# A change to a kernel

A Trainium2 kernel in raw Bass. Each change is traced through the code before it is run; then its result is given, and at the end why.

## The inputs

The reference program's inputs, by name, type and shape:

~~~text
x: float32 [64, 32, 256]
ctx_1024: float32 [64, 257, 256]
L0_xattn_Wk: float32 [256, 256]
L0_xattn_Wv: float32 [256, 256]
L0_xattn_bv: float32 [256]
L0_xattn_Wq: float32 [256, 256]
L0_xattn_bq: float32 [256]
L0_xattn_Wo: float32 [256, 256]
L0_xattn_bo: float32 [256]
L0_attn_w_qkv: float32 [256, 3072]
L0_attn_w_gate: float32 [256, 1024]
L0_attn_w_out: float32 [1024, 256]
L0_ffn_gate_w: float32 [8, 256]
L0_ffn_w1: float32 [8, 1024, 256]
L0_ffn_w2: float32 [8, 256, 1024]
L0_ffn_w3: float32 [8, 1024, 256]
~~~

## The kernel

This version passes the check below. Parts that the changes do not touch are left out, as marked.

~~~python
from contextlib import ExitStack
import numpy as np
import concourse.bass as bass
from concourse import mybir
F32 = mybir.dt.float32
F32R = mybir.dt.float32r
I32 = mybir.dt.int32
U32 = mybir.dt.uint32
ALU = mybir.AluOpType
ACT = mybir.ActivationFunctionType
AX = mybir.AxisListType
P = 128
B, T, D = 64, 32, 256
S = 257
DC = D // P
BT = P // T
NT = B // BT
KC = S // P
H, HD = 16, 64
HF = H * HD
FC = HF // P
E, HID = 8, 1024
HC = HID // P
TOP = 2
SLOT_TILES = (TOP * NT * P + E * (P - 1)) // P
SLOTS = SLOT_TILES * P
MAXT = NT
LN_EPS = 1e-5
DEN_EPS = 1e-6
C_ID = 0
C_MASK = C_ID + P
C_TWOS = C_MASK + T
C_LOW = C_TWOS + P
C_ONES = C_LOW + P
C_BATCH = C_ONES + P
C_IOTA = C_BATCH + BT
C_STEP = C_IOTA + E
C_TILE = C_STEP + MAXT
C_I128 = C_TILE + SLOT_TILES
# ... lines 40 to 46 stand in the diff
    c[:, C_ID:C_ID + P] = p[:, None] == p[None, :]
    c[:, C_MASK:C_MASK + T] = p[:, None] % T <= np.arange(T)[None, :]
    c[:, C_TWOS:C_TWOS + P] = 2.0 * (p[:, None] // T == p[None, :] // T)
    c[:, C_LOW:C_LOW + P] = p[:, None] < p[None, :]
    c[:, C_ONES:C_ONES + P] = 1.0
    c[:, C_BATCH:C_BATCH + BT] = p[:, None] // T == np.arange(BT)[None, :]
    c[:, C_IOTA:C_IOTA + E] = np.arange(E)
    c[:, C_STEP:C_STEP + MAXT] = P * np.arange(MAXT)
    c[:, C_TILE:C_TILE + SLOT_TILES] = np.arange(SLOT_TILES)
    c[:, C_I128:C_I128 + P] = p[None, :]
# ... lines 57 to 62 stand in the diff
        return
    eng.wait_ge(sem, value)
def skewed(eng, step, first, lo, hi, last):
    for t in range(first, lo):
        step(t, t % 2)
    with eng.Fori(0, (hi - lo) // 2) as i:
        for u in range(2):
            step(lo + 2 * i + u, (lo + u) % 2)
    for t in range(hi, last):
        step(t, t % 2)
def valid(t, n):
    return not isinstance(t, int) or 0 <= t < n
# ... lines 75 to 77 left out
def build(nc, ctx, a, out):
    BASE = 16512
    TOP_ADDR = 229344
    EXP_BYTES = 2 * DC * HID * 4
    W13_AT = TOP_ADDR - E * EXP_BYTES
    EARLY = 2
    LATE_AT = W13_AT + EARLY * EXP_BYTES
    slab = ctx.enter_context(nc.sbuf_tensor("slab", [P, (TOP_ADDR - BASE) // 4], F32))
    at = {"low": BASE, "late": LATE_AT}
    def place(name, shape, dtype=F32, where="low"):
        n = 4
        for d in shape[1:]:
            n *= d
        t = nc.alloc_sbuf_tensor_at(name, shape, dtype, offset=at[where])
        at[where] += (n + 31) // 32 * 32
        return t
    con = place("con", [P, C_END])
    bn6 = [place(f"bn6_{i}", [P, NT, 6]) for i in range(3)]
# ... lines 96 to 98 left out
    sq = place("sq", [P, NT])
    eps = place("eps", [P, 1])
    tile_e = place("tile_e", [P, SLOT_TILES], I32)
    slot_row = place("slot_row", [P, SLOT_TILES], I32)
    slot_w = place("slot_w", [P, SLOT_TILES])
    experts_at = at["low"]
    x_all = place("x_all", [P, NT, D])
    gw = place("gw", [P, DC, E])
# ... lines 107 to 110 left out
    ident = con[:, C_ID:C_ID + P]
    ones = con[:, C_ONES:C_ONES + P]
# ... lines 113 to 132 left out
    bias = place("bias", [P, D])
# ... lines 134 to 138 left out
    rs = place("rs", [P, 2, 1])
# ... lines 140 to 149 left out
    att = place("att", [P, 2, FC, 2, T], where="late")
    den = place("den", [P, 2, FC * 2 * T], where="late")
    neg = place("neg", [P, 2, 512], where="late")
    ex = place("ex", [P, 2, 512], where="late")
# ... lines 154 to 201 stand in the diff
    w_hi = place("w_hi", [P, 6, PC], F32R)
    w_lo = place("w_lo", [P, 6, PC], F32R)
# ... lines 204 to 212 left out
    ps = ctx.enter_context(nc.psum_tensor("ps", [P, 8, 512], F32))
    xn_d = nc.dram_tensor("xn_d", ((NT + 1) * P, D), F32, kind="Internal").ap()
    def sem(name):
        return ctx.enter_context(nc.semaphore(name))
    l_con, l_wx, l_wo, l_z = (sem(n) for n in ("l_con", "l_wx", "l_wo", "l_z"))
    XQ = 4
# ... lines 219 to 222 left out
    l_w13 = sem("l_w13")
    s_st, s_var, s_part, s_sqrt, s_rstd, s_bvb, s_mm, s_ev, s_zero, s_split_hi, s_split_lo = (
        sem(n) for n in ("s_st", "s_var", "s_part", "s_sqrt", "s_rstd", "s_bvb", "s_mm", "s_ev", "s_zero", "s_split_hi", "s_split_lo"))
    (x_ln, x_tr, x_xnT, x_qk, x_qkT, x_sc, x_max, x_nmax, x_exp, x_plast, x_pt, x_pT, x_pv, x_norm, x_ct, x_cT,
     x_out, x_bias, x_x1, x_bn) = (sem("x_" + n) for n in (
         "ln", "tr", "xnT", "qk", "qkT", "sc", "max", "nmax", "exp", "plast", "pt", "pT", "pv", "norm", "ct", "cT",
         "out", "bias", "x1", "bn"))
    (a_ln, a_tr, a_hi, a_lo, a_qk, a_neg, a_e, a_qku, a_gt, a_gtu, a_v, a_vu, a_sc, a_att, a_den, a_de, a_rec, a_norm,
     a_num, a_o, a_y, a_x2, a_bn) = (sem("a_" + n) for n in (
# ... lines 232 to 241 stand in the diff
         "xs", "xtr", "xh", "xl", "up", "dn", "uhi", "ulo", "dhi", "dlo", "silu", "h", "t", "hh", "hl",
         "y", "st"))
    f_w2 = [sem("f_w2a"), sem("f_w2b")]
# ... lines 245 to 247 left out
    def _(sp):
        for buf, name in ((wq, "Wq"), (wk, "Wk"), (wv, "Wv"), (wo, "WoT")):
            sp.dma_start(buf[:, :, :], a[name].rearrange("(c p) n -> p c n", p=P)).then_inc(l_wx, 16)
# ... lines 251 to 268 left out
        sp.dma_start(w_out[:, :, :], a["w_out"].rearrange("(c p) n -> p c n", p=P)).then_inc(l_wo, 16)
        sp.dma_start(gw[:, :, :], a["gate"].rearrange("(c p) n -> p c n", p=P)).then_inc(l_wo, 16)
# ... lines 271 to 274 left out
                load(X_LO + 2 * i + u, u)
        for t in range(X_HI, NT):
# ... lines 277 to 300 stand in the diff
                wait(sp, f_dlo, 2 * (t - 1) + c + 1)
                sp.dma_start(w2_sb[:, c * HC // 2:(c + 1) * HC // 2, :].rearrange("p c d -> p (c d)"),
                             a["w2"][bass.ds(e, 1), :, c * HC // 2 * D:(c + 1) * HC // 2 * D].rearrange("e p n -> (e p) n")).then_inc(f_w2[c], 16)
        sp.wait_ge(r_done, 1)
# ... lines 305 to 307 left out
        sp.wait_ge(f_st, 16 * SLOT_TILES)
    @block.gpsimd
    def _(pool):
# ... lines 311 to 317 left out
        with pool.Fori(0, NT // 2) as i:
            for p in range(2):
# ... lines 320 to 322 left out
                pool.tensor_tensor(row, row, bias[:, :], ALU.add).then_inc(x_bias, 1)
                pool.wait_ge(l_stage[p], 16 * i + 16)
                pool.tensor_copy(hi_all[:, bass.ds(t * SW, SW)], stage[:, p, :]).then_inc(s_split_hi, 1)
# ... lines 326 to 340 stand in the diff
            pool.wait_ge(f_y, t + 1)
            wait(pool, f_st, 16 * t)
            pool.indirect_dma_start(out, bass.IndirectOffsetOnAxis(slot_row[:, t:t + 1], 0), y_sb[:, :], None,
                                    compute_op=ALU.add).then_inc(f_st, 16)
# ... lines 345 to 350 left out
    def _(pe):
# ... lines 352 to 357 left out
        for dc in range(DC):
# ... lines 359 to 362 left out
        for dc in range(DC):
# ... lines 364 to 367 left out
        for dc in range(DC):
# ... lines 369 to 377 left out
        def tr(t, p):
# ... lines 379 to 451 left out
        NR = NT // 2
# ... lines 453 to 462 left out
        def across(bank, f):
            for half in range(2):
                cols = slice(f + half * P, f + (half + 1) * P)
                for dc in range(DC):
                    m = mm3(ps[:, bank, half * 2 * P:(half + 1) * 2 * P], wa_hi[:, dc, cols], wa_lo[:, dc, cols],
                            xT_hi[:, dc, :], xT_lo[:, dc, :], dc == 0, dc == DC - 1)
# ... lines 469 to 481 stand in the diff
            for j in range(2):
                n = 2 * s + j
# ... lines 484 to 489 left out
        def a_scores(r, s):
            wait(pe, a_qku, 8 * r + 8)
            wait(pe, a_o, 8 * r)
            for c in range(FC):
                for b in range(BT):
                    tok = slice(s * P + b * T, s * P + (b + 1) * T)
                    for h in range(2):
                        rows = slice(h * HD, (h + 1) * HD)
# ... lines 498 to 507 left out
        def a_nums(r, s):
            wait(pe, a_norm, 2 * r + s + 1)
# ... lines 510 to 515 stand in the diff
                        rows = slice(b * T, (b + 1) * T)
                        m = pe.matmul(ps[h * HD:(h + 1) * HD, 4 + b, (s * FC + c) * T:(s * FC + c + 1) * T],
                                      v_sb[rows, s, (2 * c + h) * HD:(2 * c + h + 1) * HD], att[rows, s, c, h, :],
                                      start=True, stop=True, tile_position=(b * T, h * HD))
            m.then_inc(a_num, 1)
        def a_proj(r, u, s):
# ... lines 522 to 524 left out
            rows = slice(s * P, (s + 1) * P)
            for c in range(FC):
                m = mm3(ps[:, 6, s * D:(s + 1) * D], goh[:, c, rows], gol[:, u, c, rows], w_out_hi[:, c, :], w_out_lo[:, c, :],
# ... lines 528 to 533 stand in the diff
                wait(pe, a_lo, r + 1)
                a_qks(r, range(0, 2))
# ... lines 536 to 543 stand in the diff
                if now:
                    a_values(r, s)
            a_trs(r + 1)
# ... lines 547 to 585 stand in the diff
            wait(pe, f_xs, 16 * (t + 1))
            wait(pe, f_xl, t)
            for dc in range(DC):
# ... lines 589 to 602 left out
        def down(t):
# ... lines 604 to 607 left out
            for c in range(HC):
                half_ = c // (HC // 2)
# ... lines 610 to 637 left out
    def _(act):
# ... lines 639 to 646 left out
        def deviation(n):
            act.wait_ge(s_var, n + 1)
            act.activation(rstd[n][:, :], rstd[n][:, :], ACT.Sqrt, bias=eps[:, 0:1]).then_inc(s_sqrt, 1)
# ... lines 650 to 692 left out
        NR = NT // 2
# ... lines 694 to 699 left out
        def elu_parts(r, ns):
            for n in ns:
                wait(act, a_qk, 8 * r + n + 1)
                wait(act, a_e, 8 * r + n - 1)
                act.activation(neg[:, n % 2, :], ps[:, n % 4, :], ACT.Relu, scale=-1.0).then_inc(a_neg, 1)
                wait(act, a_neg, 8 * r + n + 1)
                wait(act, a_qku, 8 * r + n - 1)
                act.activation(ex[:, n % 2, :], neg[:, n % 2, :], ACT.Exp, scale=-1.0).then_inc(a_e, 1)
# ... lines 708 to 716 left out
        def gated_hi(r, u, s):
            wait(act, a_o, 8 * r + 4 * s + 4)
            wait(act, a_y, r)
            rows = slice(s * P, (s + 1) * P)
            for k in range(2):
                cs = slice(4 * k, 4 * k + 4)
                act.activation(goh[:, cs, rows], goT[:, u, cs, rows], ACT.Copy).then_inc(a_gh, 1)
        def den_ev(r):
# ... lines 725 to 738 stand in the diff
                    act.activation(goT[:, u, 2 * n:2 * n + 2, :].rearrange("p c n -> p (c n)"), ps[:, n, :], ACT.Tanh,
                                   scale=0.5).then_inc(a_gtu, 1)
            for s in range(2):
                if before:
                    gated_hi(r - 1, 1 - u, s)
                if now:
                    for j in range(2):
                        wait(act, a_v, 4 * r + 2 * s + j + 1)
                        wait(act, a_num, 2 * (r - 1) + s + 1)
                        act.activation(v_sb[:, s, j * 512:(j + 1) * 512], ps[:, 2 * s + j, :], ACT.Copy).then_inc(a_vu, 1)
# ... lines 749 to 765 stand in the diff
            for c in cs:
                wait(act, f_up, 4 * (t - 1) + c + 1)
                act.activation(w_hi[:, c, :].rearrange("p (c n) -> p c n", c=DC),
                               w13[:, bass.ds(e, 1), c % 2, :, c // 2 * 512:(c // 2 + 1) * 512].rearrange("p a c n -> p (a c) n"),
                               ACT.Copy).then_inc(f_uhi, 1)
# ... lines 771 to 801 left out
        def expert(t):
            return act.value_load(tile_e[0:1, bass.ds(t, 1)], min_val=0, max_val=E - 1) if valid(t, SLOT_TILES) else None
        def fstep(t):
# ... lines 805 to 809 left out
            x_hi(t + 1)
            up_hi(t + 1, (3,), e)
# ... lines 812 to 818 stand in the diff
        x_hi(0)
# ... lines 820 to 826 left out
    def _(dve):
        def row(t):
            return x_all[:, bass.ds(t, 1), :].rearrange("p a d -> p (a d)")
        def stats_of(t, n, done):
            dve.bn_stats(bn6[n][:, bass.ds(t, 1), :].rearrange("p a d -> p (a d)"), row(t)).then_inc(done, 1)
        def variance(n, done):
            even, odd = (lambda k: bn6[n][:, :, k]), (lambda k: bn6[n][:, :, 3 + k])
            dve.wait_ge(done, NT)
            dve.tensor_tensor(mean[n][:, :], even(1), odd(1), ALU.add).then_inc(s_part, 1)
            dve.tensor_tensor(half[:, :], even(1), odd(1), ALU.subtract).then_inc(s_part, 1)
            dve.tensor_tensor(rstd[n][:, :], even(2), odd(2), ALU.add).then_inc(s_part, 1)
            dve.wait_ge(s_part, 7 * n + 3)
            dve.tensor_scalar(mean[n][:, :], mean[n][:, :], 0.5, None, ALU.mult).then_inc(s_part, 1)
            dve.tensor_scalar(half[:, :], half[:, :], 0.5, None, ALU.mult).then_inc(s_part, 1)
            dve.wait_ge(s_part, 7 * n + 5)
            dve.tensor_tensor(sq[:, :], half[:, :], half[:, :], ALU.mult).then_inc(s_part, 1)
            dve.tensor_scalar(rstd[n][:, :], rstd[n][:, :], 1.0 / D, None, ALU.mult).then_inc(s_part, 1)
            dve.wait_ge(s_part, 7 * n + 7)
            dve.tensor_tensor(rstd[n][:, :], rstd[n][:, :], sq[:, :], ALU.add).then_inc(s_var, 1)
            dve.wait_ge(s_sqrt, n + 1)
            dve.reciprocal(rstd[n][:, :], rstd[n][:, :]).then_inc(s_rstd, 1)
            dve.wait_ge(s_rstd, n + 1)
        def normed(dst, t, n, done):
            dve.tensor_scalar(dst, row(t), mean[n][:, bass.ds(t, 1)], rstd[n][:, bass.ds(t, 1)],
                              ALU.subtract, ALU.mult).then_inc(done, 1)
# ... lines 852 to 861 left out
        def ln(t, p):
# ... lines 863 to 905 left out
        NR = NT // 2
# ... lines 907 to 924 left out
        def elu(r, n):
# ... lines 926 to 929 left out
            dst = kT if n % 2 else qT
            dve.scalar_tensor_tensor(dst[:, n // 2 * 2:n // 2 * 2 + 2, :].rearrange("p c n -> p (c n)"), ps[:, n % 4, :], 0.0,
                                     ex[:, n % 2, :], ALU.max, ALU.add).then_inc(a_qku, 1)
        def recip(r, k):
            if not valid(r, NR):
                return
# ... lines 936 to 946 stand in the diff
                g = goT[:, u, :, s * P + b * T:s * P + (b + 1) * T]
                num = ps[:, 4 + b, s * FC * T:(s + 1) * FC * T].rearrange("p (c t) -> p c t", t=T)
                dve.scalar_tensor_tensor(g, g, 1.0, num, ALU.add, ALU.mult).then_inc(a_o, 1)
        def pair(t, n):
            return t[:, 2 * n:2 * n + 2, :].rearrange("p c n -> p (c n)")
        def gated_lo(r, u, s):
            rows = slice(s * P, (s + 1) * P)
            for k in range(2):
                cs = slice(4 * k, 4 * k + 4)
                wait(dve, a_gh, 4 * r + 2 * s + k + 1)
                dve.tensor_tensor(gol[:, u, cs, rows], goT[:, u, cs, rows], goh[:, cs, rows].bitcast(F32),
                                  ALU.subtract).then_inc(a_gl, 1)
        def w_out_lows():
            for n in range(4):
                dve.wait_ge(a_wh, n + 1)
                dve.tensor_tensor(pair(w_out_lo, n), pair(w_out, n), pair(goh, n).bitcast(F32),
                                  ALU.subtract).then_inc(a_wl, 1)
        def x2(r):
# ... lines 965 to 970 stand in the diff
                masks(r - 1)
            elu(r, 0)
# ... lines 973 to 979 stand in the diff
            elu(r, 5)
            elu(r, 6)
# ... lines 982 to 1006 stand in the diff
                return
            for c in cs:
                wait(dve, f_uhi, 4 * t + c + 1)
                dve.tensor_tensor(w_lo[:, c, :].rearrange("p (c n) -> p c n", c=DC),
                                  w13[:, bass.ds(e, 1), c % 2, :, c // 2 * 512:(c // 2 + 1) * 512].rearrange("p a c n -> p (a c) n"),
# ... lines 1012 to 1069 stand in the diff
            cur = 1 - cur
        end = tiles[cur]
        link(dve.tensor_tensor(cmp2[:, :, :], con[:, C_TILE:C_TILE + SLOT_TILES].rearrange("p (t a) -> p t a", a=1).to_broadcast([P, SLOT_TILES, E]),
# ... lines 1073 to 1113 stand in the diff
            for c in range(2):
                wait(dve, f_dhi, 2 * t + c + 1)
                src = w2_sb[:, c * HC // 2:(c + 1) * HC // 2, :].rearrange("p c d -> p (c d)")
                dve.tensor_tensor(w_lo[:, 4 + c, :], src, w_hi[:, 4 + c, :].bitcast(F32), ALU.subtract).then_inc(f_dlo, 1)
# ... lines 1118 to 1136 left out
        def fstep(t):
# ... lines 1138 to 1141 left out
            up_lo(t + 1, (2,), e)
            x_lo(t + 1)
            up_lo(t + 1, (3,), e)
# ... lines 1145 to 1150 stand in the diff
            fstep(t)
        for t in range(SLOT_TILES - 1, SLOT_TILES + 1):
# ... lines 1153 to 1186 left out
~~~

## The check

Each version is built for the chip and then run in the instruction-level simulator with its race detector on. The run must end, and the outputs must be finite and agree with the reference within bounds. A version can fail by a data race, a semaphore race, a deadlock, NaN or inf, wrong values, a read of memory that it has not written, or a refusal by the build. The simulator fills memory that was never written with NaN and refuses most reads of bytes that still belong to an earlier tile.

## Change 1, to the kernel above

~~~diff
--- before.py
+++ after.py
@@ -40,7 +40,10 @@
 C_ID1 = C_I128 + P
 C_SPARE1 = C_ID1 + NT
 C_EPS2 = C_SPARE1 + 1
-C_END = C_EPS2 + 1
+C_OWNER = C_EPS2 + 1
+C_LOCAL = C_OWNER + E
+C_END = C_LOCAL + 1
+assert E * MAXT == P
 def constants():
     c = np.zeros((P, C_END), np.float32)
     p = np.arange(P)
@@ -57,6 +60,8 @@
     c[:, C_ID1:C_ID1 + NT] = p[:, None] + P * np.arange(NT)[None, :] + 1
     c[:, C_SPARE1] = p + NT * P + 1
     c[:, C_EPS2] = 2.0 * DEN_EPS
+    c[:, C_OWNER:C_OWNER + E] = p[:, None] // MAXT == np.arange(E)[None, :]
+    c[:, C_LOCAL] = p % MAXT
     return c
 def wait(eng, sem, value):
     if isinstance(value, int) and value <= 0:
@@ -154,48 +159,60 @@
     w_out_lo = place("w_out_lo", [P, FC, D], F32R, "late")
     goh = place("goh", [P, FC, 2 * P], F32R, "late")
     assert at["late"] <= TOP_ADDR - 2 * DC * 4 * HF * 4
+    final_at = at["low"]
     qT = place("qT", [P, FC, 2 * P])
     kT = place("kT", [P, FC, 2 * P])
     xT_hi = place("xT_hi", [P, DC, 2 * P], F32R)
     xT_lo = place("xT_lo", [P, DC, 2 * P], F32R)
     v_sb = place("v_sb", [P, 2, HF])
-    gol = nc.alloc_sbuf_tensor_at("gol", [P, 2, FC, 2 * P], F32R, offset=at["low"])
-    goT = place("goT", [P, 2, FC, 2 * P])
+    gol = nc.alloc_sbuf_tensor_at("gol", [P, 2, FC, 2 * P], F32R, offset=W13_AT)
+    goT = nc.alloc_sbuf_tensor_at("goT", [P, 2, FC, 2 * P], F32, offset=W13_AT)
     xn2 = place("xn2", [P, 2, D])
+    PC = 1024
+    xn3 = place("xn3", [P, 2, 2, D])
+    xT3 = place("xT3", [P, DC, 2 * P])
+    mean3 = place("mean3", [P, 2])
+    dif3 = place("dif3", [P, 2])
+    sum3 = place("sum3", [P, 2])
+    sq3 = place("sq3", [P, 2])
+    rstd3 = place("rstd3", [P, 2])
+    shift3 = place("shift3", [P, 2])
+    sc = place("sc", [P, 2, E])
+    m8 = place("m8", [P, 2, 8])
+    i8 = place("i8", [P, 2, 8], U32)
+    pick = place("pick", [P, 2, TOP])
+    chosen = place("chosen", [P, 2 * TOP, E])
+    both = place("both", [P, 2, E])
+    count = place("count", [P, NT + 1, E])
+    dv = place("dv", [P, 2])
+    e1 = place("e1", [P, 2])
+    e1p = place("e1p", [P, 2])
+    top_w = place("top_w", [P, 2, TOP])
+    w_h = place("w_h", [P, 2 * TOP], F32R)
+    w_l = place("w_l", [P, 2 * TOP], F32R)
+    prod = place("prod", [P, 2 * TOP, E])
+    rank = place("rank", [P, 2 * TOP])
+    pos = place("pos", [P, 2 * TOP], I32)
+    pos_tile = place("pos_tile", [P, 2 * TOP], I32)
+    pos_in = place("pos_in", [P, 2 * TOP], I32)
+    tilef = place("tilef", [P, 2 * TOP])
+    inf = place("inf", [P, 2 * TOP])
+    vtile = place("vtile", [P, 2 * TOP])
+    in_tile = place("in_tile", [P, 2 * TOP, P], F32R)
+    in_slot = place("in_slot", [P, 2 * TOP, P])
+    what = place("what", [P, 2 * TOP, 3, P], F32R)
+    table = place("table", [P, 3, P])
+    tiles = [place(f"tiles{i}", [P, 4 + E]) for i in range(2)]
     assert at["low"] <= W13_AT, (at, W13_AT)
-    PC = 1024
-    at["low"] = experts_at + 10 * PC * 4
-    at["late"] = LATE_AT
-    xn3 = place("xn3", [P, NT, D], where="late")
-    assert at["late"] <= LATE_AT + EXP_BYTES
-    xT3 = place("xT3", [P, 2, DC, P])
-    IN_SLOTS = 4
-    sc = place("sc", [P, NT, E])
-    m8 = place("m8", [P, NT, 8])
-    i8 = place("i8", [P, NT, 8], U32)
-    i8f = place("i8f", [P, NT, 8])
-    first = place("first", [P, NT, E])
-    second = place("second", [P, NT, E])
-    both = place("both", [P, NT, E])
-    scan = [place(f"scan{i}", [P, NT + 8, E]) for i in range(2)]
+    at["low"] = final_at
     cmp = place("cmp", [P, E, MAXT])
-    tiles = [place(f"tiles{i}", [P, 4 + E]) for i in range(2)]
-    slot = place("slot", [P, NT, E])
-    prod = place("prod", [P, NT, E])
-    posf = place("posf", [P, TOP * NT])
-    pos = place("pos", [P, TOP * NT], I32)
-    pos_tile = place("pos_tile", [P, TOP * NT], I32)
-    pos_in = place("pos_in", [P, TOP * NT], I32)
-    tilef = place("tilef", [P, TOP * NT])
-    inf = place("inf", [P, TOP * NT])
-    top_w = place("top_w", [P, TOP, NT])
+    own = place("own", [P, 2, E])
+    first = place("first", [P, 2])
+    goal = place("goal", [P, 1])
+    real = place("real", [P, 1])
+    sel = place("sel", [P, SLOT_TILES])
     cmp2 = place("cmp2", [P, SLOT_TILES, E])
     tef = place("tef", [P, SLOT_TILES])
-    dv = place("dv", [P, NT])
-    e1 = place("e1", [P, NT])
-    in_tile = place("in_tile", [P, TOP * NT, SLOT_TILES])
-    what = place("what", [P, TOP * NT, 2, SLOT_TILES])
-    in_slot = place("in_slot", [P, IN_SLOTS, 4, P])
     spare = place("spare", [P, SLOT_TILES])
     assert at["low"] <= W13_AT, (at, W13_AT)
     at["low"] = experts_at
@@ -232,10 +249,13 @@
          "ln", "tr", "hi", "lo", "qk", "neg", "e", "qk_used", "gate", "gate_used", "v", "v_used", "sc", "att", "den",
          "de", "rec", "norm", "num", "o", "y", "x2", "bn"))
     a_gh, a_gl, a_wh, a_wl, a_wr = (sem("a_" + n) for n in ("gate_hi", "gate_lo", "w_out_hi", "w_out_lo", "w_out_round"))
-    g_ln, g_tr, g_xT, g_mm, g_sc, g_max, g_idx, r_step, r_d, r_e1, r_sum, r_in, r_tab, r_map, r_done = (
-        sem(n) for n in ("g_ln", "g_tr", "g_xT", "g_mm", "g_sc", "g_max", "g_idx", "r_step", "r_d", "r_e1",
-                         "r_sum", "r_in", "r_tab", "r_map", "r_done"))
-    g_keep = sem("g_keep")
+    (g_part, g_var, g_sq, g_rs, g_ln, g_tr, g_xT, g_mm, g_sc, g_max, g_idx, g_pick, g_dv, g_e1, g_both, g_rank, g_rk, g_w,
+     g_pos, g_what, g_tab, g_acc) = (sem("g_" + n) for n in (
+         "part", "var", "sq", "rs", "ln", "tr", "xT", "mm", "sc", "max", "idx", "pick", "dv", "e1", "both", "rank", "rank_used",
+         "w", "pos", "what", "tab", "acc"))
+    g_wp, g_pp, g_zero = sem("g_w_part"), sem("g_pos_part"), sem("g_zero")
+    g_keep = [sem("g_keep0"), sem("g_keep1")]
+    r_step, r_sum, r_sel, r_tab, r_map, r_done = (sem("r_" + n) for n in ("step", "sum", "sel", "tab", "map", "done"))
     o_init = sem("o_init")
     (f_xs, f_xtr, f_xh, f_xl, f_up, f_dn, f_uhi, f_ulo, f_dhi, f_dlo, f_silu, f_h, f_t, f_hh, f_hl, f_y,
      f_st) = (sem("f_" + n) for n in (
@@ -277,24 +297,14 @@
             load(t, t % 2)
         def load_expert(e):
             sp.dma_start(w13[:, e, :, :, :].rearrange("p w c h -> p (w c h)"), a["w13"][e, :, :]).then_inc(l_w13, 16)
-        for e in range(EARLY):
-            load_expert(e)
+        load_expert(1)
         sp.wait_ge(a_v, 4 * NT // 2)
         for e in range(E // 2, E):
             load_expert(e)
         sp.wait_ge(a_num, NT)
         sp.wait_ge(a_y, NT // 2)
-        for e in range(EARLY + 1, E // 2):
+        for e in (0, 2, 3):
             load_expert(e)
-        sp.wait_ge(a_x2, NT // 2)
-        sp.dma_start(out[0:NT * P, :].rearrange("(t p) d -> p t d", p=P), x_all[:, :, :]).then_inc(o_init, 16)
-        for q in range(XQ):
-            sp.wait_ge(g_ln, (q + 1) * NT // XQ)
-            ts = slice(q * NT // XQ, (q + 1) * NT // XQ)
-            sp.dma_start(xn_d[ts.start * P:ts.stop * P, :].rearrange("(t p) d -> p t d", p=P), xn3[:, ts, :]).then_inc(g_keep, 16)
-        sp.wait_ge(g_keep, 16 * XQ)
-        sp.wait_ge(g_tr, NT)
-        load_expert(EARLY)
         def load_w2(t):
             e = sp.value_load(tile_e[0:1, bass.ds(t, 1)], min_val=0, max_val=E - 1)
             for c in range(2):
@@ -326,15 +336,22 @@
                 pool.wait_ge(s_split_hi, t + 1)
                 pool.tensor_tensor(lo_all[:, bass.ds(t * SW, SW)], stage[:, p, :],
                                    hi_all[:, bass.ds(t * SW, SW)].bitcast(F32), ALU.subtract).then_inc(s_split_lo, 1)
+        for r in range(NT // 2):
+            rows = slice(2 * r * P, (2 * r + 2) * P)
+            pool.wait_ge(a_x2, r + 1)
+            pool.dma_start(out[rows, :].rearrange("(t p) d -> p t d", p=P), x_all[:, 2 * r:2 * r + 2, :]).then_inc(o_init, 16)
+            pool.wait_ge(g_ln, 2 * r + 2)
+            pool.dma_start(xn_d[rows, :].rearrange("(t p) d -> p t d", p=P), xn3[:, r % 2, :, :]).then_inc(g_keep[r % 2], 16)
         def gather(t):
             if not valid(t, SLOT_TILES):
                 return
             wait(pool, f_xtr, t)
             pool.indirect_dma_start(xs_sb[:, :], None, xn_d, bass.IndirectOffsetOnAxis(slot_row[:, t:t + 1], 0)).then_inc(f_xs, 16)
         pool.wait_ge(l_z, 32)
-        pool.wait_ge(o_init, 16)
+        pool.wait_ge(o_init, 16 * NT // 2)
         pool.wait_ge(r_done, 1)
-        pool.wait_ge(g_keep, 16 * XQ)
+        for p in range(2):
+            pool.wait_ge(g_keep[p], 16 * NT // 4)
         def scatter(t):
             if not valid(t, SLOT_TILES):
                 return
@@ -469,13 +486,15 @@
             return m
         def a_qks(r, ns):
             for n in ns:
+                if n == 1:
+                    wait(pe, g_rk, 2 * (r - 2))
                 if n < 4:
                     wait(pe, a_vu, 4 * (r - 1) + n + 1)
                 else:
                     wait(pe, a_qku, 8 * r + n - 3)
                 across(n % 4, (n % 2) * HF + (n // 2) * 2 * P).then_inc(a_qk, 1)
-        def a_gates(r):
-            for n in range(4):
+        def a_gates(r, ns):
+            for n in ns:
                 wait(pe, a_qku, 8 * r + n + 5)
                 across(n, 3 * HF + n * 2 * P).then_inc(a_gt, 1)
         def a_values(r, s):
@@ -510,6 +529,9 @@
             wait(pe, a_x2, r)
             wait(pe, a_vu, 4 * r + 4)
             wait(pe, a_o, 8 * r + 4 * s)
+            wait(pe, g_xT, r)
+            wait(pe, g_sc, r)
+            wait(pe, g_acc, r - 1)
             for c in range(FC):
                 for h in range(2):
                     for b in range(BT):
@@ -528,6 +550,42 @@
                         c == 0, c == FC - 1)
             if s == 1:
                 m.then_inc(a_y, 1)
+        def g_trs(r, u):
+            if not valid(r, NR):
+                return
+            wait(pe, g_ln, 2 * r + 2)
+            for dc in range(DC):
+                for s in range(2):
+                    m = pe.transpose(ps[:, 6, dc * 2 * P + s * P:dc * 2 * P + (s + 1) * P],
+                                     xn3[:, u, s, dc * P:(dc + 1) * P], ident)
+            m.then_inc(g_tr, 1)
+        def g_logits(r):
+            if not valid(r, NR):
+                return
+            wait(pe, g_xT, r + 1)
+            wait(pe, a_de, min(2 * r + 4, NT))
+            for s in range(2):
+                for dc in range(DC):
+                    m = pe.matmul(ps[:, 5, s * E:(s + 1) * E], xT3[:, dc, s * P:(s + 1) * P], gw[:, dc, :],
+                                  start=dc == 0, stop=dc == DC - 1)
+            m.then_inc(g_mm, 1)
+        def g_ranks(r):
+            if not valid(r, NR):
+                return
+            wait(pe, g_both, r + 1)
+            wait(pe, a_vu, min(4 * r + 12, 2 * NT))
+            pe.matmul(ps[:, 1, 0:2 * E], con[:, C_LOW:C_LOW + P], both[:, :, :].rearrange("p t e -> p (t e)"), start=True, stop=False)
+            pe.matmul(ps[:, 1, 0:2 * E], ones, count[:, 2 * r:2 * r + 2, :].rearrange("p t e -> p (t e)"),
+                      start=False, stop=True).then_inc(g_rank, 1)
+        def g_table(r):
+            if not valid(r, NR):
+                return
+            wait(pe, g_what, r + 1)
+            wait(pe, a_de, min(2 * r + 6, NT))
+            for n in range(2 * TOP):
+                m = pe.matmul(ps[:, 4, 0:3 * P], in_tile[:, n, :], what[:, n, :, :].rearrange("p k s -> p (k s)"),
+                              start=n == 0, stop=n == 2 * TOP - 1)
+            m.then_inc(g_tab, 1)
         def astep(r, u):
             now, before = valid(r, NR), valid(r - 1, NR)
             if now:
@@ -536,8 +594,15 @@
             if before:
                 a_dens(r - 1)
             if now:
-                a_qks(r, range(2, 8))
-                a_gates(r)
+                a_qks(r, range(2, 6))
+            g_trs(r - 2, u)
+            if now:
+                a_qks(r, range(6, 8))
+                a_gates(r, range(0, 2))
+            g_logits(r - 2)
+            g_table(r - 3)
+            if now:
+                a_gates(r, range(2, 4))
             for s in range(2):
                 if before:
                     a_nums(r - 1, s)
@@ -547,39 +612,22 @@
             for s in range(2):
                 if before:
                     a_proj(r - 1, 1 - u, s)
+                if s == 0:
+                    g_ranks(r - 2)
                 if now:
                     a_scores(r, s)
         a_trs(0)
         pe.wait_ge(s_split_lo, NPIECE)
         pe.wait_ge(l_wo, 32)
-        for r in range(NR + 1):
+        for r in range(NR + 3):
             astep(r, r % 2)
-        def gstep(t, p):
-            if valid(t, NT):
-                wait(pe, g_ln, t + 1)
-                wait(pe, g_xT, t - 1)
-                for dc in range(DC):
-                    m = pe.transpose(ps[:, p, dc * P:(dc + 1) * P],
-                                     xn3[:, t, dc * P:(dc + 1) * P], ident)
-                m.then_inc(g_tr, 1)
-            if valid(t - 1, NT):
-                wait(pe, g_xT, t)
-                wait(pe, g_sc, t - 2)
-                for dc in range(DC):
-                    m = pe.matmul(ps[:, 2 + 1 - p, 0:E], xT3[:, 1 - p, dc, :], gw[:, dc, :], start=dc == 0, stop=dc == DC - 1)
-                m.then_inc(g_mm, 1)
-        for t in range(NT + 1):
-            gstep(t, t % 2)
-        pe.wait_ge(r_sum, 1)
-        pe.matmul(ps[:, 4, 0:NT * E], con[:, C_LOW:C_LOW + P], both[:, :, :].rearrange("p t e -> p (t e)"), start=True, stop=True)
-        pe.matmul(ps[:, 5, 0:NT * E], ones, both[:, :, :].rearrange("p t e -> p (t e)"), start=True, stop=True).then_inc(r_sum, 1)
-        for q in range(TOP * NT // 4):
-            pe.wait_ge(r_in, q + 1)
-            for k in range(4):
-                n = 4 * q + k
-                m = pe.matmul(ps[:, 6, 0:2 * SLOT_TILES], in_slot[:, q % IN_SLOTS, k, :], what[:, n, :, :].rearrange("p a t -> p (a t)"),
-                              start=n == 0, stop=n == TOP * NT - 1)
-            m.then_inc(r_tab, 1)
+        wait(pe, g_both, NR)
+        pe.matmul(ps[:, 3, 0:E], ones, count[:, NT, :], start=True, stop=True).then_inc(r_sum, 1)
+        pe.wait_ge(g_acc, NR)
+        pe.wait_ge(r_sel, 1)
+        pe.matmul(ps[:, 2, 0:SLOT_TILES], table[:, 0, :], sel[:, :], start=True, stop=True)
+        pe.matmul(ps[:, 2, SLOT_TILES:2 * SLOT_TILES], table[:, 1, :], sel[:, :], start=True, stop=False)
+        pe.matmul(ps[:, 2, SLOT_TILES:2 * SLOT_TILES], table[:, 2, :], sel[:, :], start=False, stop=True).then_inc(r_tab, 1)
         def xtr(t):
             if not valid(t, SLOT_TILES):
                 return
@@ -725,14 +773,56 @@
             for s in range(2):
                 wait(act, a_den, 2 * r + s + 1)
                 act.activation(den[:, s, :], ps[:, 4 + s, :], ACT.Identity, bias=con[:, C_EPS2:C_EPS2 + 1]).then_inc(a_de, 1)
+        def g_sqrt(r):
+            if not valid(r, NR):
+                return
+            wait(act, g_var, r + 1)
+            act.activation(rstd3[:, :], rstd3[:, :], ACT.Sqrt, bias=eps[:, 0:1]).then_inc(g_sq, 1)
+        def g_lns(r, u):
+            if not valid(r, NR):
+                return
+            wait(act, g_rs, 2 * r + 2)
+            wait(act, g_keep[u], 16 * (r // 2))
+            for s in range(2):
+                act.activation(xn3[:, u, s, :], x_all[:, 2 * r + s, :], ACT.Identity, scale=rstd3[:, s:s + 1],
+                               bias=shift3[:, s:s + 1]).then_inc(g_ln, 1)
+        def g_xT_ev(r):
+            if not valid(r, NR):
+                return
+            wait(act, g_tr, r + 1)
+            wait(act, g_mm, r)
+            act.activation(xT3[:, :, :], ps[:, 6, :].rearrange("p (c d) -> p c d", c=DC), ACT.Copy).then_inc(g_xT, 1)
+        def g_exp(r):
+            if not valid(r, NR):
+                return
+            wait(act, g_dv, r + 1)
+            wait(act, g_w, r)
+            act.activation(e1[:, :], dv[:, :], ACT.Exp).then_inc(g_e1, 1)
+        def g_whats(r):
+            if not valid(r, NR):
+                return
+            wait(act, g_pos, 8 * r + 8)
+            wait(act, g_w, r + 1)
+            wait(act, g_tab, r)
+            for n in range(2 * TOP):
+                t = 2 * r + n // TOP
+                for k, factor in enumerate((con[:, C_ID1 + t:C_ID1 + t + 1], w_h[:, n:n + 1].bitcast(F32), w_l[:, n:n + 1].bitcast(F32))):
+                    m = act.activation(what[:, n, k, :], in_slot[:, n, :], ACT.Identity, scale=factor)
+            m.then_inc(g_what, 1)
         def astep(r, u):
             now, before = valid(r, NR), valid(r - 1, NR)
             if now:
                 elu_parts(r, range(0, 2))
             if before:
                 den_ev(r - 1)
+            g_sqrt(r - 2)
             if now:
-                elu_parts(r, range(2, 8))
+                elu_parts(r, range(2, 4))
+            g_lns(r - 2, u)
+            if now:
+                elu_parts(r, range(4, 8))
+            g_xT_ev(r - 2)
+            if now:
                 for n in range(4):
                     wait(act, a_gt, 4 * r + n + 1)
                     wait(act, a_y, r - 1)
@@ -749,17 +839,11 @@
             a_hi_ev(r + 1)
             if r == 0:
                 w_out_round()
+            g_exp(r - 2)
+            g_whats(r - 2)
         a_hi_ev(0)
-        for r in range(NR + 1):
+        for r in range(NR + 3):
             astep(r, r % 2)
-        deviation(2)
-        def gstep(t, p):
-            wait(act, g_tr, t + 1)
-            wait(act, g_mm, t - 1)
-            act.activation(xT3[:, p, :, :], ps[:, p, 0:D].rearrange("p (c d) -> p c d", c=DC), ACT.Copy).then_inc(g_xT, 1)
-        skewed(act, gstep, 0, 4, NT, NT)
-        act.wait_ge(r_d, 1)
-        act.activation(e1[:, :], dv[:, :], ACT.Exp).then_inc(r_e1, 1)
         def up_hi(t, cs, e):
             if not valid(t, SLOT_TILES):
                 return
@@ -812,7 +896,7 @@
             down_hi(t)
             y_ev(t - 1)
             h_hi(t)
-        act.wait_ge(o_init, 16)
+        act.wait_ge(o_init, 16 * NT // 2)
         act.wait_ge(r_map, 1)
         act.wait_ge(l_w13, 16 * E)
         up_hi(0, range(4), expert(0))
@@ -936,11 +1020,10 @@
             s, half_ = k // 2, slice(k % 2 * 256, (k % 2 + 1) * 256)
             wait(dve, a_de, 2 * r + s + 1)
             dve.reciprocal(den[:, s, half_], den[:, s, half_]).then_inc(a_rec, 1)
-        def norm_att(r):
-            for s in range(2):
-                wait(dve, a_rec, 4 * r + 2 * s + 2)
-                a = att[:, s, :, :, :].rearrange("p c h t -> p (c h t)")
-                dve.tensor_tensor(a, a, den[:, s, :], ALU.mult).then_inc(a_norm, 1)
+        def norm_att(r, s):
+            wait(dve, a_rec, 4 * r + 2 * s + 2)
+            a = att[:, s, :, :, :].rearrange("p c h t -> p (c h t)")
+            dve.tensor_tensor(a, a, den[:, s, :], ALU.mult).then_inc(a_norm, 1)
         def gated(r, u, s):
             wait(dve, a_num, 2 * r + s + 1)
             for b in range(BT):
@@ -965,6 +1048,110 @@
             rows = x_all[:, bass.ds(2 * r, 2), :].rearrange("p a d -> p (a d)")
             wait(dve, a_y, r + 1)
             dve.tensor_tensor(rows, ps[:, 6, :], rows, ALU.add).then_inc(a_x2, 1)
+        def g_stats(r):
+            rows = bn6[2][:, 2 * r:2 * r + 2, :]
+            wait(dve, a_x2, r + 1)
+            for s in range(2):
+                stats_of(2 * r + s, 2, a_bn)
+            wait(dve, a_bn, 2 * r + 2)
+            dve.tensor_tensor(mean3[:, :], rows[:, :, 1], rows[:, :, 4], ALU.add).then_inc(g_part, 1)
+            dve.tensor_tensor(dif3[:, :], rows[:, :, 1], rows[:, :, 4], ALU.subtract).then_inc(g_part, 1)
+            dve.tensor_tensor(sum3[:, :], rows[:, :, 2], rows[:, :, 5], ALU.add).then_inc(g_part, 1)
+            wait(dve, g_part, 4 * r + 3)
+            dve.scalar_tensor_tensor(sq3[:, :], dif3[:, :], 0.25, dif3[:, :], ALU.mult, ALU.mult).then_inc(g_part, 1)
+            wait(dve, g_part, 4 * r + 4)
+            dve.scalar_tensor_tensor(rstd3[:, :], sum3[:, :], 1.0 / D, sq3[:, :], ALU.mult, ALU.add).then_inc(g_var, 1)
+        def g_rstd(r):
+            if not valid(r, NR):
+                return
+            wait(dve, g_sq, r + 1)
+            dve.reciprocal(rstd3[:, :], rstd3[:, :]).then_inc(g_rs, 1)
+            wait(dve, g_rs, 2 * r + 1)
+            dve.scalar_tensor_tensor(shift3[:, :], mean3[:, :], -0.5, rstd3[:, :], ALU.mult, ALU.mult).then_inc(g_rs, 1)
+        def g_accept(r):
+            if not valid(r, NR):
+                return
+            wait(dve, g_tab, r + 1)
+            dst = table[:, :, :].rearrange("p k s -> p (k s)")
+            if r == 0:
+                dve.tensor_copy(dst, ps[:, 4, 0:3 * P]).then_inc(g_acc, 1)
+            else:
+                wait(dve, g_acc, r)
+                dve.tensor_tensor(dst, dst, ps[:, 4, 0:3 * P], ALU.add).then_inc(g_acc, 1)
+        def g_scores(r):
+            if not valid(r, NR):
+                return
+            wait(dve, g_mm, r + 1)
+            dve.tensor_copy(sc[:, :, :].rearrange("p s e -> p (s e)"), ps[:, 5, 0:2 * E]).then_inc(g_sc, 1)
+        def g_top(r):
+            if not valid(r, NR):
+                return
+            wait(dve, g_sc, r + 1)
+            for s in range(2):
+                dve.max(m8[:, s, :], sc[:, s, :]).then_inc(g_max, 1)
+            wait(dve, g_max, 2 * r + 2)
+            for s in range(2):
+                dve.max_index(i8[:, s, :], m8[:, s, :], sc[:, s, :]).then_inc(g_idx, 1)
+            wait(dve, g_e1, r)
+            dve.tensor_tensor(dv[:, :], m8[:, :, 1], m8[:, :, 0], ALU.subtract).then_inc(g_dv, 1)
+            wait(dve, g_idx, 2 * r + 2)
+            dve.tensor_copy(pick[:, :, :], i8[:, :, 0:TOP]).then_inc(g_pick, 1)
+            wait(dve, g_pick, 3 * r + 1)
+            dve.tensor_tensor(chosen[:, :, :], pick[:, :, :].rearrange("p s (k a) -> p (s k) a", a=1).to_broadcast([P, 2 * TOP, E]),
+                              con[:, C_IOTA:C_IOTA + E].rearrange("p (a e) -> p a e", a=1).to_broadcast([P, 2 * TOP, E]),
+                              ALU.is_equal).then_inc(g_pick, 1)
+            wait(dve, g_pick, 3 * r + 2)
+            wait(dve, g_rank, r)
+            by_k = chosen[:, :, :].rearrange("p (s k) e -> p s k e", k=TOP)
+            dve.tensor_tensor(both[:, :, :], by_k[:, :, 0, :], by_k[:, :, 1, :], ALU.add).then_inc(g_pick, 1)
+            wait(dve, g_pick, 3 * r + 3)
+            wait(dve, g_both, r)
+            dve.tensor_tensor(count[:, 2 * r + 1, :], count[:, 2 * r, :], both[:, 0, :], ALU.add).then_inc(r_step, 1)
+            wait(dve, r_step, r + 1)
+            dve.tensor_tensor(count[:, 2 * r + 2, :], count[:, 2 * r + 1, :], both[:, 1, :], ALU.add).then_inc(g_both, 1)
+        def g_weights(r):
+            if not valid(r, NR):
+                return
+            wait(dve, g_e1, r + 1)
+            dve.tensor_scalar(e1p[:, :], e1[:, :], 1.0, None, ALU.add).then_inc(g_wp, 1)
+            wait(dve, g_wp, 4 * r + 1)
+            dve.reciprocal(top_w[:, :, 0], e1p[:, :]).then_inc(g_wp, 1)
+            wait(dve, g_wp, 4 * r + 2)
+            dve.tensor_tensor(top_w[:, :, 1], e1[:, :], top_w[:, :, 0], ALU.mult).then_inc(g_wp, 1)
+            wait(dve, g_wp, 4 * r + 3)
+            wait(dve, g_what, r)
+            flat = top_w[:, :, :].rearrange("p s k -> p (s k)")
+            dve.tensor_copy(w_h[:, :], flat).then_inc(g_wp, 1)
+            wait(dve, g_wp, 4 * r + 4)
+            dve.tensor_tensor(w_l[:, :], flat, w_h[:, :].bitcast(F32), ALU.subtract).then_inc(g_w, 1)
+        def g_places(r):
+            if not valid(r, NR):
+                return
+            wait(dve, g_rank, r + 1)
+            seen = ps[:, 1, 0:2 * E].rearrange("p (s e) -> p s e", e=E)
+            by_k = lambda b: b[:, :, :].rearrange("p (s k) e -> p s k e", k=TOP)
+            for k in range(TOP):
+                dve.tensor_tensor(by_k(prod)[:, :, k, :], by_k(chosen)[:, :, k, :], seen, ALU.mult).then_inc(g_rk, 1)
+            wait(dve, g_rk, 2 * r + 2)
+            dve.reduce_sum(rank[:, :], prod[:, :, :], AX.X).then_inc(g_pp, 1)
+            wait(dve, g_pp, 7 * r + 1)
+            dve.tensor_copy(pos[:, :], rank[:, :]).then_inc(g_pp, 1)
+            wait(dve, g_pp, 7 * r + 2)
+            dve.tensor_scalar(pos_in[:, :], pos[:, :], P - 1, None, ALU.bitwise_and).then_inc(g_pp, 1)
+            dve.tensor_scalar(pos_tile[:, :], pos[:, :], P.bit_length() - 1, None, ALU.logical_shift_right).then_inc(g_pp, 1)
+            wait(dve, g_pp, 7 * r + 4)
+            dve.tensor_copy(inf[:, :], pos_in[:, :]).then_inc(g_pp, 1)
+            dve.tensor_copy(tilef[:, :], pos_tile[:, :]).then_inc(g_pp, 1)
+            wait(dve, g_pp, 7 * r + 6)
+            dve.scalar_tensor_tensor(vtile[:, :], pick[:, :, :].rearrange("p s k -> p (s k)"), float(MAXT), tilef[:, :],
+                                     ALU.mult, ALU.add).then_inc(g_pp, 1)
+            wait(dve, g_what, r)
+            for n in range(2 * TOP):
+                dve.tensor_scalar(in_slot[:, n, :], con[:, C_I128:C_I128 + P], inf[:, n:n + 1], None, ALU.is_equal).then_inc(g_pos, 1)
+            wait(dve, g_pp, 7 * r + 7)
+            wait(dve, g_tab, r)
+            for n in range(2 * TOP):
+                dve.tensor_scalar(in_tile[:, n, :], con[:, C_I128:C_I128 + P], vtile[:, n:n + 1], None, ALU.is_equal).then_inc(g_pos, 1)
         def astep(r, u):
             before = valid(r - 1, NR)
             if before:
@@ -973,7 +1160,10 @@
             elu(r, 1)
             recip(r - 1, 0)
             elu(r, 2)
+            g_rstd(r - 2)
             recip(r - 1, 1)
+            if before:
+                norm_att(r - 1, 0)
             elu(r, 3)
             elu(r, 4)
             recip(r - 1, 2)
@@ -982,25 +1172,34 @@
             recip(r - 1, 3)
             elu(r, 7)
             if before:
-                norm_att(r - 1)
+                norm_att(r - 1, 1)
+            g_accept(r - 3)
+            g_scores(r - 2)
             a_lns(r + 1)
             if before:
-                for s in range(2):
-                    gated(r - 1, 1 - u, s)
-                    gated_lo(r - 1, 1 - u, s)
+                gated(r - 1, 1 - u, 0)
+                gated_lo(r - 1, 1 - u, 0)
+            g_top(r - 2)
+            if before:
+                gated(r - 1, 1 - u, 1)
+                gated_lo(r - 1, 1 - u, 1)
             a_lo_ev(r + 1)
             if r == 0:
                 w_out_lows()
+            g_weights(r - 2)
+            g_places(r - 2)
             if before:
                 x2(r - 1)
-                wait(dve, a_x2, r)
-                for s in range(2):
-                    stats_of(2 * (r - 1) + s, 2, a_bn)
+                g_stats(r - 1)
+        for b in tiles:
+            dve.memset(b[:, 0:4], 0.0).then_inc(g_zero, 1)
+        dve.memset(count[:, 0, :], 0.0).then_inc(g_zero, 1)
+        dve.wait_ge(g_zero, 3)
         dve.wait_ge(s_split_lo, NPIECE)
         dve.wait_ge(l_z, 32)
         a_lns(0)
         a_lo_ev(0)
-        for r in range(NR + 1):
+        for r in range(NR + 3):
             astep(r, r % 2)
         def up_lo(t, cs, e):
             if not valid(t, SLOT_TILES):
@@ -1012,58 +1211,18 @@
                                   w_hi[:, c, :].bitcast(F32).rearrange("p (c n) -> p c n", c=DC), ALU.subtract).then_inc(f_ulo, 1)
         def expert(t):
             return dve.value_load(tile_e[0:1, bass.ds(t, 1)], min_val=0, max_val=E - 1) if valid(t, SLOT_TILES) else None
-        variance(2, a_bn)
-        def g_lns(t, p):
-            if not valid(t, NT):
-                return
-            normed(xn3[:, bass.ds(t, 1), :].rearrange("p a d -> p (a d)"), t, 2, g_ln)
-        def pick(t, p):
-            if not valid(t, NT):
-                return
-            wait(dve, g_mm, t + 1)
-            dve.tensor_copy(sc[:, bass.ds(t, 1), :].rearrange("p a n -> p (a n)"), ps[:, 2 + p, 0:E]).then_inc(g_sc, 1)
-        def gstep(t, p):
-            g_lns(t + 2, p)
-            pick(t, p)
-        skewed(dve, gstep, -2, 4, NT - 2, NT)
-        dve.wait_ge(g_sc, NT)
-        for t in range(NT):
-            dve.max(m8[:, t, :], sc[:, t, :]).then_inc(g_max, 1)
-        dve.wait_ge(g_max, NT)
-        for t in range(NT):
-            dve.max_index(i8[:, t, :], m8[:, t, :], sc[:, t, :]).then_inc(g_idx, 1)
-        dve.wait_ge(g_idx, NT)
-        steps = [0]
+        steps = [NR]
         def link(m):
             steps[0] += 1
             m.then_inc(r_step, 1)
             dve.wait_ge(r_step, steps[0])
-        dve.tensor_tensor(dv[:, :], m8[:, :, 1], m8[:, :, 0], ALU.subtract).then_inc(r_d, 1)
-        link(dve.tensor_copy(i8f[:, :, :], i8[:, :, :]))
-        iota = con[:, C_IOTA:C_IOTA + E].rearrange("p (a e) -> p a e", a=1).to_broadcast([P, NT, E])
-        for k, dst in enumerate((first, second)):
-            link(dve.tensor_tensor(dst[:, :, :], i8f[:, :, k:k + 1].to_broadcast([P, NT, E]), iota, ALU.is_equal))
-        dve.tensor_tensor(both[:, :, :], first[:, :, :], second[:, :, :], ALU.add).then_inc(r_sum, 1)
-        for b in scan:
-            link(dve.memset(b[:, 0:8, :], 0.0))
-        for b in tiles:
-            link(dve.memset(b[:, 0:4], 0.0))
-        dve.wait_ge(r_e1, 1)
-        link(dve.tensor_scalar(dv[:, :], e1[:, :], 1.0, None, ALU.add))
-        link(dve.reciprocal(top_w[:, 0, :], dv[:, :]))
-        link(dve.tensor_tensor(top_w[:, 1, :], e1[:, :], top_w[:, 0, :], ALU.mult))
-        dve.wait_ge(r_sum, 2)
-        link(dve.tensor_copy(scan[0][:, 8:, :], ps[:, 5, 0:NT * E].rearrange("p (t e) -> p t e", e=E)))
-        cur = 0
-        for d in (1, 2, 4, 8):
-            link(dve.tensor_tensor(scan[1 - cur][:, 8:, :], scan[cur][:, 8:, :], scan[cur][:, 8 - d:8 - d + NT, :], ALU.add))
-            cur = 1 - cur
-        seen = scan[cur]
-        total = seen[:, 8 + NT - 1, :]
-        link(dve.tensor_tensor(cmp[:, :, :], total.rearrange("p (e a) -> p e a", a=1).to_broadcast([P, E, MAXT]),
+        dve.wait_ge(r_sum, 1)
+        link(dve.tensor_tensor(cmp[:, :, :], ps[:, 3, 0:E].rearrange("p (e a) -> p e a", a=1).to_broadcast([P, E, MAXT]),
                                con[:, C_STEP:C_STEP + MAXT].rearrange("p (a m) -> p a m", a=1).to_broadcast([P, E, MAXT]),
                                ALU.is_gt))
         link(dve.reduce_sum(tiles[0][:, 4:], cmp[:, :, :], AX.X))
+        dve.tensor_copy(own[:, 1, :], tiles[0][:, 4:]).then_inc(r_step, 1)
+        steps[0] += 1
         cur = 0
         for d in (1, 2, 4):
             link(dve.tensor_tensor(tiles[1 - cur][:, 4:], tiles[cur][:, 4:], tiles[cur][:, 4 - d:4 - d + E], ALU.add))
@@ -1073,41 +1232,23 @@
                                end[:, 4:].rearrange("p (a e) -> p a e", a=1).to_broadcast([P, SLOT_TILES, E]), ALU.is_ge))
         link(dve.reduce_sum(tef[:, :], cmp2[:, :, :], AX.X))
         dve.tensor_scalar(tile_e[:, :], tef[:, :], float(E - 1), None, ALU.min).then_inc(r_map, 1)
-        dve.wait_ge(r_map, 1)
-        link(dve.tensor_tensor(slot[:, :, :], ps[:, 4, 0:NT * E].rearrange("p (t e) -> p t e", e=E), seen[:, 7:7 + NT, :], ALU.add))
-        link(dve.scalar_tensor_tensor(slot[:, :, :], end[:, 3:3 + E].rearrange("p (a e) -> p a e", a=1).to_broadcast([P, NT, E]),
-                                      float(P), slot[:, :, :], ALU.mult, ALU.add))
-        for k, chosen in enumerate((first, second)):
-            link(dve.tensor_tensor(prod[:, :, :], chosen[:, :, :], slot[:, :, :], ALU.mult))
-            link(dve.reduce_sum(posf[:, k * NT:(k + 1) * NT], prod[:, :, :], AX.X))
-        link(dve.tensor_copy(pos[:, :], posf[:, :]))
-        dve.tensor_scalar(pos_tile[:, :], pos[:, :], P.bit_length() - 1, None, ALU.logical_shift_right).then_inc(r_step, 1)
-        dve.tensor_scalar(pos_in[:, :], pos[:, :], P - 1, None, ALU.bitwise_and).then_inc(r_step, 1)
+        owner = con[:, C_OWNER:C_OWNER + E]
+        dve.tensor_tensor(own[:, 0, :], end[:, 3:3 + E], owner, ALU.mult).then_inc(r_step, 1)
+        dve.tensor_tensor(own[:, 1, :], own[:, 1, :], owner, ALU.mult).then_inc(r_step, 1)
         steps[0] += 2
         dve.wait_ge(r_step, steps[0])
-        dve.tensor_copy(tilef[:, :], pos_tile[:, :]).then_inc(r_step, 1)
-        dve.tensor_copy(inf[:, :], pos_in[:, :]).then_inc(r_step, 1)
+        link(dve.reduce_sum(first[:, :], own[:, :, :], AX.X))
+        dve.tensor_tensor(goal[:, :], first[:, 0:1], con[:, C_LOCAL:C_LOCAL + 1], ALU.add).then_inc(r_step, 1)
+        dve.tensor_tensor(real[:, :], first[:, 1:2], con[:, C_LOCAL:C_LOCAL + 1], ALU.is_gt).then_inc(r_step, 1)
         steps[0] += 2
         dve.wait_ge(r_step, steps[0])
-        link(dve.tensor_tensor(in_tile[:, :, :], con[:, C_TILE:C_TILE + SLOT_TILES].rearrange("p (a t) -> p a t", a=1).to_broadcast([P, TOP * NT, SLOT_TILES]),
-                               tilef[:, :].rearrange("p (n a) -> p n a", a=1).to_broadcast([P, TOP * NT, SLOT_TILES]), ALU.is_equal))
-        for k in range(TOP):
-            half_ = slice(k * NT, (k + 1) * NT)
-            dve.tensor_tensor(what[:, half_, 0, :], in_tile[:, half_, :],
-                              con[:, C_ID1:C_ID1 + NT].rearrange("p (t a) -> p t a", a=1).to_broadcast([P, NT, SLOT_TILES]),
-                              ALU.mult)
-            dve.tensor_tensor(what[:, half_, 1, :], in_tile[:, half_, :],
-                              top_w[:, k, :].rearrange("p (t a) -> p t a", a=1).to_broadcast([P, NT, SLOT_TILES]), ALU.mult)
-        for q in range(TOP * NT // 4):
-            wait(dve, r_tab, q - IN_SLOTS + 1)
-            dve.tensor_tensor(in_slot[:, q % IN_SLOTS, :, :], con[:, C_I128:C_I128 + P].rearrange("p (a s) -> p a s", a=1).to_broadcast([P, 4, P]),
-                              inf[:, 4 * q:4 * q + 4].rearrange("p (n a) -> p n a", a=1).to_broadcast([P, 4, P]),
-                              ALU.is_equal).then_inc(r_in, 1)
-        up_lo(0, range(4), expert(0))
-        dve.wait_ge(r_tab, TOP * NT // 4)
-        link(dve.tensor_scalar(spare[:, :], ps[:, 6, 0:SLOT_TILES], 0.0, con[:, C_SPARE1:C_SPARE1 + 1], ALU.is_equal, ALU.mult))
-        link(dve.tensor_copy(slot_w[:, :], ps[:, 6, SLOT_TILES:2 * SLOT_TILES]))
-        dve.scalar_tensor_tensor(slot_row[:, :], ps[:, 6, 0:SLOT_TILES], -1.0, spare[:, :], ALU.add, ALU.add).then_inc(r_done, 1)
+        dve.tensor_scalar(sel[:, :], con[:, C_TILE:C_TILE + SLOT_TILES], goal[:, :], real[:, :], ALU.is_equal, ALU.mult).then_inc(r_sel, 1)
+        dve.wait_ge(r_tab, 1)
+        link(dve.tensor_scalar(spare[:, :], ps[:, 2, 0:SLOT_TILES], 0.0, con[:, C_SPARE1:C_SPARE1 + 1], ALU.is_equal, ALU.mult))
+        link(dve.tensor_copy(slot_w[:, :], ps[:, 2, SLOT_TILES:2 * SLOT_TILES]))
+        dve.scalar_tensor_tensor(slot_row[:, :], ps[:, 2, 0:SLOT_TILES], -1.0, spare[:, :], ALU.add, ALU.add).then_inc(r_done, 1)
+        dve.wait_ge(r_done, 1)
+        up_lo(0, range(2), expert(0))
         def down_lo(t):
             if not valid(t, SLOT_TILES):
                 return
@@ -1145,6 +1286,7 @@
             down_lo(t)
             h_lo(t)
         x_lo(0)
+        up_lo(0, range(2, 4), expert(0))
         for t in range(2):
             fstep(t)
         with dve.Fori(2, SLOT_TILES - 1) as t:
~~~

### Trace

1. Hunks in order.
- Constants: `C_OWNER` and `C_LOCAL`; C_END becomes 766.
- SBUF layout: `gol` and `goT` move to W13_AT; routing buffers become pair-sized; late ones start at `final_at`.
- Semaphores: a new `g_*` set, with `g_keep` as two.
- SP: expert 1 early, 4-7, then 0, 2, 3; `out` and `xn_d` stores leave.
- Pool: takes those stores.
- PE: `g_trs` (bank 6), `g_logits` (5), `g_table` (4), `g_ranks` (1), a tail in banks 3 and 2.
- ACT: `g_sqrt`, `g_lns`, `g_xT_ev`, `g_exp`, `g_whats`.
- DVE: `g_stats` to `g_places`, split `norm_att`, a shorter tail, split `up_lo(0)`.

2. Does sharing an offset break `gol` and `goT`? The old code also gave both one offset, and `gated_lo` writes each element from its own `goT` element. EXP_BYTES is 16384, and `goT` is 2·8·256·4 = 16384, exactly expert 0's slot. `load_expert(0)` now follows `sp.wait_ge(a_num, NT)` and `sp.wait_ge(a_y, NT // 2)`; a_y = 8 means the last projection has read `gol`. Expert 1 starts 16384 higher. Loads are 1+4+3 = 8, so `l_w13` reaches 16·8. Closed.

3. Space. From `final_at`: qT to xn2 30720, xn3 4096, xT3 2048, small tiles 1696, in_tile and in_slot 4096, what 6144, table 1536, tiles 128: 50464, against 47104 before. Growth is 3360 bytes; the base includes left-out lines, so no total forms.

4. LayerNorm chain. `g_var` is r+1, `g_sq` r+1, `g_rs` two per r, `g_ln` two per r. May `g_stats(r-1)` overwrite `rstd3` while ACT still reads it in `g_lns(r-2)`? DVE has passed `g_scores(r-2)`, which waits g_mm; PE's logits wait g_xT, behind g_tr, behind g_ln 2(r-2)+2. Closed. Arithmetic: 0.25·dif² + sum/D, and shift −0.5·(sum of means)·rstd, both right.

5. `xn3[u]` reuse. `g_lns(r)` waits `g_keep[u]` ≥ 16·(r//2): r=0 none, r=2 16, r=7 48. The next store on that semaphore is issued after this wait, so 16s do not mix. PE's earlier reads end before `g_xT_ev(r-2)`, which ACT passed. `o_init` totals 8·16 = 128, equal to `16 * NT // 2`.

6. Bank 1. `g_ranks(r-2)` waits a_vu 4(r-2)+12 = 4r+4, so this step's values have left. At step r, `a_qks` waits g_rk 2(r-2), covering ranks r-3. At r=8 and 9, no qks run; g_both of the new pair comes from DVE after the previous `g_places`. The bank of `a_trs` is left out.

7. Banks 4, 5, 6. Table and logits at step r wait a_de 2r, so both denominators are evacuated. `a_nums(r-1)` waits g_xT r-1, g_sc r-1 and g_acc r-2: exactly logits r-2 and table r-3. At r=9, logits(7) depends on `g_rstd(7)`, which DVE issues after `gated(7)`. Bank 6 at `g_trs` follows `x2(r-2)` through g_rs and g_ln. Closed: the g_sc and g_acc waits separate the engines per bank, as the Trainium skill's PSUM page demands.

8. Deadlock, step r=4. DVE elu(2) needs ACT's parts, behind `g_sqrt(2)`, whose g_var came in DVE step 3. `g_lns(2)` needs g_rs after elu(2); PE's `g_trs(2)` follows qks 2-5, then qks 6-7 feed ACT, which evacuates xT3. `g_ranks(2)` needs `g_top(2)`, placed after gated half 0 and not behind gated half 1. `g_places` follows g_rank; ACT's `g_whats` follows it; DVE's next `g_what` wait is in step 5. No cycle.

9. Routing buffers. `count` rows are distinct, row 0 memset and waited by g_zero 3. `both` waits g_rank r. `dv` waits g_e1, `e1` waits g_w, `w_h` waits g_what, `in_tile` waits g_tab. g_pos is 8 per r; g_pp is 7 per r. Final r_step starts at NR = 8, matching eight increments in `g_top`.

10. Values. Rank is LOW·both + ones·count. vtile = 16e + rank//128 lies in 0..127. `sel` picks tile = first+local when local < the expert's tiles. `own[:, 1]` copies tile counts before the scan reuses tiles[0]; the following link waits the raised step count. In bank 2, the second `start=True` clears written-bits, not the finished first block's data (the Trainium skill, PSUM page). Ids up to 2048 are small integers; weights are split hi/lo.

11. Expert overlay. `up_hi(0)` writes four w_hi chunks, 16384 bytes, exactly x_all at `experts_at`, after ACT waits o_init 128 and r_map. w_lo starts 24576 up and may lie over live routing tiles; `dve.wait_ge(r_done, 1)` now precedes `up_lo(0, range(2), ...)`, by which r_tab has passed. Closed.

12. xn3 now lies in the expert area, and the last two `xn_d` stores (r=6, 7) are awaited only by Pool. Can something overwrite xn3 before g_keep? Gathers and all that depends on them follow Pool's wait. SP's w2 load shows only `sp.wait_ge(r_done, 1)`. Whether `w2_sb` overlaps xn3 rests on left-out placements, so this stays a risk, not a finding.

13. The early memsets of `tiles` and `count` precede `dve.wait_ge(s_split_lo, NPIECE)`. Whether that region held earlier buffers is likewise left out; the printed places put it past xn3 with no alias shown.

14. Weighing: the printed counts, banks and order all hold. The riskiest new access is `g_table` and `g_logits` in banks shared with numerators, closed by a_de before and g_sc/g_acc after. The residue is the unordered w2 load against xn3's last stores, which would be a data race if the bytes overlap. A pass is the likelier forecast.

Verdict before the run: it passes the check (chance of passing: 62 in 100).

### Result

The version passed the check. It also gave the right result on a Trainium2 chip.

## Why change 1 passed

A near version failed with a data race:

~~~text
RaceCondition: Single-core race (core 0)
WRITE(w_lo_161) without proper synchronization with prior op READ(spare_159) which is DVE instruction #790, but this WRITE is only synchronized with DVE instructions through #789.
Prior Instruction I-8834 : DVE TensorScalarPtr wait:S[r_step]>=23 out=[dt.int32@slot_row_63_set:[[39, 128], [1, 39]]] in=[dt.float32@ps_set+1024:[[4096, 128], [1, 39]], -1, dt.float32@spare_159_set:[[39, 128], [1, 39]]] op0=AluOpType.add reverse0=False op1=AluOpType.add reverse1=False apply_transpose=False is_tensor_scalar_addr=False is_scalar_tensor_tensor=True is_tensor_tensor_scan=False negate_second_output=False  update:S[r_done]++1
[cut]
~~~

From that version to this one:

~~~diff
--- before.py
+++ after.py
@@ -1248,5 +1248,5 @@
         link(dve.tensor_copy(slot_w[:, :], ps[:, 2, SLOT_TILES:2 * SLOT_TILES]))
         dve.scalar_tensor_tensor(slot_row[:, :], ps[:, 2, 0:SLOT_TILES], -1.0, spare[:, :], ALU.add, ALU.add).then_inc(r_done, 1)
-        dve.wait_ge(r_map, 1)
+        dve.wait_ge(r_done, 1)
         up_lo(0, range(2), expert(0))
         def down_lo(t):
~~~

The tightest place is the overlay at the start of the expert phase. `spare` is placed after `at["low"] = final_at`; `w_lo` is placed after the reset to `experts_at`, behind the 24576 bytes of `w_hi`. The message confirms that the two share bytes.

The last reader of `spare` is the `scalar_tensor_tensor` that writes `slot_row` and increments `r_done`. Its `r_step` wait recounts to 23: 8 from `g_top`, 13 up to `goal` and `real`, then `spare` and `slot_w`. `dve.wait_ge(r_done, 1)` holds DVE until that reader completes, and only then issues `up_lo(0, range(2), ...)`.

The near version waited on `r_map` there. That semaphore is raised by the earlier `tile_e` instruction, so the wait covers nothing issued later. The message says so: the write to `w_lo` is synchronized through DVE #789, while the `spare` read is #790.

The rule comes from the message: a later DVE write needs a wait or an explicit drain that covers the earlier DVE read, and queue position alone does not count. The Trainium skill measures same-engine read-after-write without a semaphore as unsafe; it does not say what this write-after-read does. The near version on a chip: not run.

The trace in hindsight. The forecast was right. Step 11 decided it: it saw that `w_lo` "may lie over live routing tiles" and quoted the `r_done` wait. Its reason "by which r_tab has passed" is true but is not the protection of `spare`, since `dve.wait_ge(r_tab, 1)` stands earlier anyway; `r_done` adds completion of the `spare` read, and `spare` is not named.

Step 3, "Growth is 3360 bytes", omits `con`: 757 to 766 columns pads from 3040 to 3072 bytes, so the low end grows by 3392. The build accepted it.

Steps 12 and 13 rested on left-out placements. The pass settles that the checker finds no race there; the chip's correct output does not by itself rule one out. Step 6 left the bank of `a_trs` open in the same way.

To carry over. When a change lets a later phase's buffer lie over routing scratch, find the scratch's last reader and check that the wait before the first overwriting instruction covers that reader, even when both run on DVE.
